# A change to a kernel

A Trainium2 kernel in raw Bass. Each change is traced through the code before it is run; then its result is given, and at the end why.

## The kernel

This version passes the check below. Parts that the changes do not touch are left out, as marked.

~~~python
from contextlib import ExitStack, contextmanager
from math import pi
import concourse.bass as bass
from concourse import mybir
F32 = mybir.dt.float32
BF16 = mybir.dt.bfloat16
U8 = mybir.dt.uint8
F8 = mybir.dt.float8e4
F16 = mybir.dt.float16
I32 = mybir.dt.int32
U32 = mybir.dt.uint32
ALU = mybir.AluOpType
ACT = mybir.ActivationFunctionType
AX = mybir.AxisListType.X
P = 128
# ... lines 16 to 28 left out
def gnn(nc, x, src, dst, edge_attr, edge_weight, node_type, node_vec, W1, b1, W2, b2, emb, adaptW, gamma, beta, out):
    N, H = x.shape
    E, R = edge_attr.shape
    G = emb.shape[1]
    NB = -(-N // P)
    LAST = N - (NB - 1) * P
    NP = NB * P
    SP_ = 125
    SPW = 112
    assert 0 < SPW < SP_ - 1
    ST = E // SP_
    assert SP_ * ST == E
    WD = H + 1 + G
    with ExitStack() as ctx:
        def sb(name, shape, dt=F32, c=ctx):
            return c.enter_context(nc.sbuf_tensor(name, shape, dt))
        def ps(name, shape, dt=F32, c=ctx):
            return c.enter_context(nc.psum_tensor(name, shape, dt))
# ... lines 47 to 53 left out
        def own_semaphores():
            before = nc.snapshot_sems()
            yield
            nc.all_engine_barrier()
            nc.clear_and_free_semaphores(nc.allocated_since(before))
# ... lines 59 to 68 left out
        GR = 2
        GB = P // GR
# ... lines 71 to 76 left out
        KG = NB * GR
# ... lines 78 to 92 left out
        assert SH * AL == P and ER * P - E <= HALO
# ... lines 94 to 96 left out
        assert AGAIN * WT == NWIN * WE - E and 0 <= AGAIN < P and WE <= E < NWIN * WE + 1
        assert 2 * W0 == ND and FILLED < W0
        assert ND % DG == 0 and DROP * HOME > SLOTS and QC * P == ND * GB and ND // 5 * 5 == ND and E % AL == 0 and ST % AL == 0
# ... lines 100 to 111 left out
        mult = sb("mult", [P, NB])
# ... lines 113 to 139 left out
        ones_w = sb("ones_w", [P, P], BF16)
# ... lines 141 to 152 left out
        def setup(edges_in, first_memsets):
# ... lines 154 to 156 left out
            with nc.Block() as block, ExitStack() as c:
                tp = ps("tp", [P, 512], c=c)
# ... lines 159 to 168 left out
                def _(dve):
# ... lines 170 to 180 left out
                    nc.vector.memset(ones_w[:, :], 1.0)
# ... lines 182 to 223 left out
        def adapted(block, c, emb_n, dst_n):
            eT = sb("eT", [G, 4 * P], c=c)
            pt = ps("pt", [G, 512], c=c)
            pq = ps("pq", [P, 512], c=c)
# ... lines 228 to 250 left out
            def copies(act):
                for n, (a, b) in enumerate(lots):
# ... lines 253 to 255 left out
                    nc.scalar.activation(eT[:, 0:(b - a) * P], pt[:, 0:(b - a) * P], ACT.Copy).then_inc(s_eTc, 1)
                    act.wait_ge(s_q, n + 1)
                    nc.scalar.activation(dst_n[:, a:b, H + 1:WD], pq[:, 0:(b - a) * G].rearrange("p (s g) -> p s g", g=G), ACT.Copy).then_inc(s_qc, 1)
# ... lines 259 to 277 left out
        def index_edges(pair_k, pair_b, zero, win, io_k, dst_sb, src_sb, ew, et, zt, s_edges, s_zt, s_zd, s_degT):
            with ExitStack() as c:
# ... lines 280 to 285 left out
                assert KP * 4 == NR and NT <= P and NG * 5 == PAIRS and QC >= 2 * KP // 2
# ... lines 287 to 294 left out
                ohhi = pair_b[0:SP_, :, :].rearrange("p n t -> p (n t)")[:, 0:NR * HI].rearrange("p (k h) -> p k h", h=HI)
                above = sb("i_above", [P, P], F32, c)
                cnt = sb("cnt", [P, QC], F32, c)
                upto = sb("i_upto", [P, QC], F32, c)
                bound_i = sb("bound_i", [P, QC], I32, c)
                bound = sb("bound", [P, QC], F32, c)
                at_f = sb("at_f", [P, QC], F32, c)
                at_u = sb("at_u", [P, QC], U32, c)
                at_i = sb("at_i", [P, 3, QC], I32, c)
                type_i = sb("i_typei", [P, 1], I32, c)
                type_f = sb("i_typef", [P, 1], F32, c)
                ohz = sb("i_ohz", [NT, 2, ZW], BF16, c)
                etT = sb("i_etT", [G, NT], F32, c)
                tab = sb("i_tab", [NT, 3, 2, G], BF16, c)
                f_i = sb("f_i", [P, QG, P], I32, c)
                lane = sb("lane", [P, QG, P], BF16, c)
                dl = sb("dl", [P, QG, P], F32, c)
                is_d = sb("is_d", [P, 2, QG, P], BF16, c)
                off = sb("off", [P, QG, P], F32, c)
                combo = sb("combo", [P, QG, P], BF16, c)
                degp = sb("degp", [P, QC, GR], F32, c)
                bad = sb("bad", [P, 3], F32, c)
# ... lines 317 to 323 stand in the diff
                s_eT, s_eTc, s_q, s_tab = sem("i_eT"), sem("i_eTc"), sem("i_q"), sem("i_tab")
                s_ohz, s_pz, s_pzc = sem("i_ohz"), sem("i_pz"), sem("i_pzc")
                s_st, s_key, s_cwr = sem("i_st"), sem("i_key"), sem("i_cwr")
                s_edge, s_at = sem("i_edge"), sem("i_at")
                s_near = [sem(f"i_near{g}") for g in range(NG)]
                s_ch, s_pair, s_tr, s_deg = sem("i_ch"), sem("i_pair"), sem("i_tr"), sem("i_deg")
                s_cp = [sem("i_cpb"), sem("i_cpk")]
                s_bad, s_badT = sem("i_bad"), sem("i_badT")
                s_z = sem("i_z")
                nodes_of = lambda n: range(2 * n, min(2 * n + 2, NB))
                with nc.Block() as block:
                    def copies(act):
                        for g in range(NG):
                            cols = slice(g * QG * P, (g + 1) * QG * P)
                            act.wait_ge(s_tr, g + 1)
                            for n, to in enumerate((pair_b, pair_k)):
                                nc.scalar.activation(to[:, cols, :], pP[:, n, 0:QG * P].unsqueeze(2).to_broadcast([P, QG * P, 2]),
                                                     ACT.Copy).then_inc(s_cp[n], 1)
                            for n in range(5 * g, 5 * g + 5):
                                act.wait_ge(s_pz, n + 1)
                                m = len(nodes_of(n))
                                got = pZ[:, n % 2, 0:m * 6 * G].rearrange("p (b t e g) -> p b t e g", t=3, e=2, g=G)
                                nc.scalar.activation(embp[:, 2 * n:2 * n + m, :, :], got[:, :, :, 0, :], ACT.Copy)
                                nc.scalar.activation(qp[:, 2 * n:2 * n + m, :, :], got[:, :, :, 1, :], ACT.Copy).then_inc(s_pzc, 1)
# ... lines 348 to 358 left out
                    def _(sp):
# ... lines 360 to 372 left out
                        with nc.allow_non_contiguous_dma(reason="a word per node"):
                            sp.dma_start(degT.rearrange("(c l d) -> l c d", l=P, d=GR), degp[:, :, :]).then_inc(s_degT, 16)
                        sp.wait_ge(s_st, 32)
                    @block.gpsimd
                    def _(pool):
                        nc.gpsimd.iota(io_i[:, :], pattern=[[1, P]], base=0, channel_multiplier=0).then_inc(s_io, 1)
                        nc.gpsimd.iota(type_i[:, :], pattern=[[0, 1]], base=0, channel_multiplier=1).then_inc(s_io, 1)
                        nc.gpsimd.iota(bound_i[:, :], pattern=[[GR * P, QC]], base=0, channel_multiplier=GR).then_inc(s_io, 1)
# ... lines 381 to 390 left out
                    def _(pe):
                        win.pe_start(pe)
                        for q in range(4):
                            pe.wait_ge(s_lo, q + 1)
                            for k in range(KP):
                                m = nc.tensor.matmul(pC[:, 0:QC], ohlo[:, q % 2, k, :], ohhi[:, q * KP + k, 0:QC],
# ... lines 397 to 399 left out
                        nc.tensor.matmul(pC[:, 64:64 + QC], above[:, :], cnt[:, :], start=True, stop=False)
                        nc.tensor.matmul(pC[:, 64:64 + QC], ones[:, :], upto[:, :], start=False, stop=True).then_inc(s_sum, 1)
                        pe.wait_ge(s_et, 16)
                        nc.tensor.transpose(pQ[0:G, 0:NT], et[:, 0, :], ident[0:NT, 0:NT]).then_inc(s_eT, 1)
                        pe.wait_ge(s_eTc, 1)
                        nc.tensor.matmul(pQ[0:NT, P:P + G], etT[:, :], awT[:, :]).then_inc(s_q, 1)
                        pe.wait_ge(s_tab, 1)
                        for g in range(NG):
# ... lines 408 to 415 left out
                            for n in range(5 * g, 5 * g + 5):
# ... lines 417 to 419 left out
                                for b in nodes_of(n):
                                    at = b * P - g * ZW
                                    m = nc.tensor.matmul(pZ[:, n % 2, (b % 2) * 6 * G:(b % 2 + 1) * 6 * G], ohz[:, g % 2, at:at + P],
# ... lines 423 to 427 left out
                    def _(dve):
# ... lines 429 to 446 left out
                        nc.vector.tensor_tensor(ohhi[:, :, :].rearrange("p k (a t) -> p k a t", t=2), twos(HI, NR),
                                                a2[:, 1, :, :].unsqueeze(2).to_broadcast([SP_, NR, HI // 2, 2]), ALU.is_equal)
                        for q in range(4):
                            if q >= 2:
                                dve.wait_ge(s_lof, q - 1)
                            nc.vector.tensor_tensor(ohlo[:, q % 2, :, :].rearrange("p k (a t) -> p k a t", t=2), twos(P, KP),
                                                    a2[:, 0, q * KP:(q + 1) * KP, :].unsqueeze(2).to_broadcast([SP_, KP, P // 2, 2]),
                                                    ALU.is_equal).then_inc(s_lo, 1)
                        dve.wait_ge(s_lof, 4)
                        nc.vector.tensor_copy(cnt[:, :], pC[:, 0:QC])
# ... lines 457 to 462 left out
                        nc.vector.tensor_scalar(at_f[:, :], pC[:, 64:64 + QC], -1.0, 0.0, ALU.add, ALU.max)
# ... lines 464 to 476 left out
                        nc.vector.tensor_copy(etT[:, :], pQ[0:G, 0:NT]).then_inc(s_eTc, 1)
                        def types(q):
# ... lines 479 to 484 left out
                            nc.vector.tensor_scalar(ohz[:, q % 2, 0:b - a], zt[:, q % 2, 0:b - a], type_f[0:NT, :], None, ALU.is_equal)
# ... lines 486 to 488 left out
                        nc.vector.tensor_copy(et[:, 1, :], pQ[0:NT, P:P + G])
# ... lines 490 to 501 left out
                        for g in range(NG):
# ... lines 503 to 509 left out
                            for d in range(GR):
                                step(nc.vector.tensor_scalar(is_d[:, d, :, :], dl[:, :, :], float(d), None, ALU.is_equal))
# ... lines 512 to 514 left out
                            for d in range(GR):
# ... lines 516 to 529 left out
        def edge_windows(c):
            CT = 8
            chunks = [(a, min(a + CT, WT)) for a in range(0, WT, CT)]
            pairs_of = lambda q: (chunks[q][1] - chunks[q][0]) // 2
            assert WT % CT == 0 and len(chunks) % 2 == 0
# ... lines 535 to 539 left out
            attrT = sb("w_attrT", [2 * R, CT // 2, P], F32, c)
            hid = sb("w_hid", [2 * H + 1, CT // 2, P], F32, c)
# ... lines 542 to 545 left out
            diag = sb("w_diag", [P, P], BF16, c)
            before = sb("w_before", [P, P], BF16, c)
            label = sb("w_label", [P, 1], F32, c)
# ... lines 549 to 552 left out
            off_b = sb("w_offb", [P, NB], BF16, c)
            ahead = sb("w_ahead", [P, 1], F32, c)
            meta = sb("w_meta", [P, WT, 3], F32, c)
            inv = sb("w_inv", [P, WT], F32, c)
            sx = sb("w_sx", [P, WT], F32, c)
            sxb = sb("w_sxb", [P, WT], BF16, c)
            dcol = sb("w_dcol", [P, 1], F32, c)
            home = sb("w_home", [P, WT], F32, c)
            rcol = sb("w_rcol", [P, 1], F32, c)
            io_s = sb("w_ios", [P, NB, WT], BF16, c)
            cont = sb("w_cont", [P, NB, WT], BF16, c)
            go_on = sb("w_goon", [P, WT], BF16, c)
            oh = sb("w_oh", [P, NB, WT], BF16, c)
            run = sb("w_run", [P, NB, WT], BF16, c)
            tot = sb("w_tot", [P, NB], BF16, c)
            to_here = sb("w_tohere", [P, P], BF16, c)
            rk = sb("w_rk", [P, NB, WT], BF16, c)
            rank = sb("w_rank", [P, WT], F32, c)
            rmax = sb("w_rmax", [P, 1], F32, c)
            pos = sb("w_pos", [P, WT], F32, c)
            slot = sb("w_slot", [P, WT], U32, c)
            pay = sb("w_pay", [P, WT, PW], F32, c)
# ... lines 575 to 581 stand in the diff
            s_pay, s_free = sem("w_pay"), sem("w_free")
            s_sc = [sem(f"w_sc{q}") for q in range(MC)]
            s_diag, s_lab, s_tot, s_off, s_offb, s_ch = sem("w_diag"), sem("w_lab"), sem("w_tot"), sem("w_off"), sem("w_offb"), sem("w_ch")
            s_pe, s_pool, s_sp = sem("w_pe"), sem("w_pool"), sem("w_sp")
            last_n = chunks[-1][1] - chunks[-1][0]
            def load_keys(sp, w):
                at = sp.value_load(block_at[0:1, bass.ds(w, 1)], min_val=0, max_val=E - WE)
                sp.wait_ge(s_kf, w + 1)
                sp.sem_inc(s_sp, 1)
                sp.dma_start(kwin[:, :], keyT[bass.ds(at, WE)].rearrange("(p j) -> p j", p=P)).then_inc(s_win, 16)
                sp.dma_start(cwin[:, :], cwT[bass.ds(at, WE)].rearrange("(p j) -> p j", p=P)).then_inc(s_win, 16)
                return at
            def load_attr(sp, w, at):
                sp.wait_ge(s_T, w * MC + MC)
                sp.sem_inc(s_sp, 1)
                sp.dma_start(attr[:, :, :], edge_attr[bass.ds(at, WE), :].rearrange("(p j) f -> p j f", p=P)).then_inc(s_attr, 16)
            def pool_start(pool):
                pool.wait_ge(s_init, 1)
                for n in range(last_n):
                    pool.dma_start(seed[n * P:(n + 1) * P, :], ones[:, 0:4]).then_inc(s_sc[MC - 1], 16)
                pool.wait_ge(s_sc[MC - 1], 16 * last_n)
                pool.sem_inc(s_free, MC - 1)
# ... lines 604 to 617 left out
                    if q or not released:
                        release(pool, w, q)
            def pool_end(pool):
                pool.wait_ge(s_sc[MC - 1], 16 * last_n * (NWIN + 1))
            def pe_start(pe):
                pe.sem_inc(s_T, MC)
                pe.sem_inc(s_h, 1)
                pe.sem_inc(s_g, 1)
            def transposes(pe, w, q):
                if q == 0:
                    pe.wait_ge(s_attr, w * 16 + 16)
                    pe.sem_inc(s_pe, 1)
                pe.wait_ge(s_aT, w * MC + q + 1)
                pe.sem_inc(s_pe, 1)
                for i in range(pairs_of(q)):
                    t = chunks[q][0] + 2 * i
                    x_ = nc.tensor.transpose(pT[0:2 * R, i * P:(i + 1) * P], attr[:, t:t + 2, :].rearrange("p t f -> p (t f)"), ident[:, :])
                x_.then_inc(s_T, 1)
            def hidden(pe, w, q):
                n = pairs_of(q)
                pe.wait_ge(s_aT, w * MC + q + 2)
                pe.wait_ge(s_hid, w * MC + q + 1)
# ... lines 640 to 668 stand in the diff
                                     ones[0:2 * H + 1, 0:1].to_broadcast([2 * H + 1, CT // 2 * P]), ACT.Copy).then_inc(s_hid, 1)
                act.wait_ge(s_hid, 1)
                act.sem_inc(s_aT, 1)
            def act_parts(act, w, n):
                if 1 <= n < MC + 1:
                    q = n - 1
                    m = pairs_of(q)
                    act.wait_ge(s_h, w * MC + q + 2)
                    act.wait_ge(s_g, w * MC + q + 1)
                    nc.scalar.activation(hid[0:2 * H, 0:m, :].rearrange("h t e -> h (t e)"), pH[0:2 * H, 0:m * P],
                                         ACT.Silu, bias=b1c2[:, :]).then_inc(s_hid, 1)
                if n < MC:
                    m = pairs_of(n)
                    act.wait_ge(s_T, w * MC + n + 1 + MC)
                    act.wait_ge(s_h, w * MC + n + 1)
                    nc.scalar.activation(attrT[:, 0:m, :].rearrange("r t e -> r (t e)"), pT[0:2 * R, 0:m * P],
                                         ACT.Copy).then_inc(s_aT, 1)
            def dve_start(dve):
                nc.vector.memset(pay[:, :, :], 0.0)
                nc.vector.memset(slot[:, :], 0)
                nc.vector.memset(go_on[:, :], 0.0)
# ... lines 690 to 694 left out
                nc.vector.tensor_scalar(to_here[:, :], above_b[:, :], last_p[:, :], None, ALU.add)
# ... lines 696 to 702 left out
            def fields(dve, w):
# ... lines 704 to 714 left out
                step(nc.vector.tensor_scalar(diag[:, :], ident_b[:, :], d_f[:, 0:1], None, ALU.mult))
                dve.sem_inc(s_diag, 1)
                nc.vector.tensor_tensor(label[:, :], held[:, :], d_f[:, WT - 1:WT], ALU.subtract)
                nc.vector.tensor_scalar(sx[:, :], f_i[:, 0, :], rcol[:, :], None, ALU.add)
                nc.vector.tensor_scalar(f_i[:, 4, :], f_i[:, 4, :], 16, None, ALU.logical_shift_right)
                nc.vector.tensor_tensor(go_on[:, 1:WT], d_f[:, 1:WT], d_f[:, 0:WT - 1], ALU.is_equal)
                nc.vector.tensor_scalar(same[:, :], d_f[:, :], d_f[:, 0:1], None, ALU.is_equal)
                step(nc.vector.tensor_tensor(ahead[:, :], d_f[:, WT - 1:WT], dcol[:, :], ALU.subtract))
                nc.vector.scalar_tensor_tensor(label[:, :], label[:, :], last_p[:, :], d_f[:, WT - 1:WT], ALU.mult, ALU.add)
                nc.vector.tensor_scalar(meta[:, :, 1:3], f_i[:, 2:4, :].rearrange("p c t -> p t c"), 1.0, None, ALU.add)
                nc.vector.tensor_copy(sxb[:, :], sx[:, :])
                nc.vector.scalar_tensor_tensor(base_e[:, :], f_i[:, 4, :], float(NB * DG * P - DG), d_f[:, :], ALU.mult, ALU.add)
                nc.vector.tensor_scalar(home[:, :], sx[:, :], HOME, -float(DG), ALU.mult, ALU.add)
                nc.vector.tensor_scalar(dcol[:, :], dcol[:, :], 1.0, None, ALU.add)
                nc.vector.tensor_tensor(dtop[:, :], dtop[:, :], ahead[:, :], ALU.max)
                step(nc.vector.tensor_copy(cont[:, :, :], go_on[:, :].unsqueeze(1).to_broadcast([P, NB, WT])))
                nc.vector.tensor_copy(held[:, :], d_f[:, WT - 1:WT])
                nc.vector.tensor_tensor(whole[:, :], d_f[:, 0:1], d_f[:, WT - 1:WT], ALU.is_equal)
                nc.vector.tensor_tensor(home[:, :], home[:, :], base_e[:, :], ALU.add)
                step(nc.vector.tensor_tensor(oh[:, :, :], io_s[:, :, :], sxb[:, :].unsqueeze(1).to_broadcast([P, NB, WT]), ALU.is_equal))
                assert step.n == 6
            def counts(dve, w):
                step = window_chain(dve, w, 6)
# ... lines 738 to 744 stand in the diff
                assert step.n == 9
            def ranks(dve, w, part):
                step = window_chain(dve, w, {1: 9, 2: 10, 3: 13}[part])
                if part == 1:
                    dve.wait_ge(s_offb, w + 1)
                    nc.vector.scalar_tensor_tensor(carry[:, :], off_b[:, :], whole[:, :], run[:, :, WT - 1], ALU.mult, ALU.add)
                    step(nc.vector.tensor_tensor(rk[:, :, :], off_b[:, :].unsqueeze(2).to_broadcast([P, NB, WT]),
                                                 same[:, :].unsqueeze(1).to_broadcast([P, NB, WT]), ALU.mult))
                if part == 2:
                    step(nc.vector.tensor_tensor(rk[:, :, :], rk[:, :, :], run[:, :, :], ALU.add))
                    step(nc.vector.tensor_tensor(rk[:, :, :], rk[:, :, :], oh[:, :, :], ALU.mult))
                    step(nc.vector.tensor_reduce(rank[:, :], rk[:, :, :].rearrange("p s j -> p j s"), AX, ALU.add))
                if part == 3:
                    nc.vector.tensor_reduce(rmax[:, :], rank[:, :], AX, ALU.max)
                    step(nc.vector.scalar_tensor_tensor(pos[:, :], rank[:, :], float(DG), home[:, :], ALU.mult, ALU.add))
                    step(nc.vector.tensor_tensor(rtop[:, :], rtop[:, :], rmax[:, :], ALU.max))
                    assert step.n == 15
            def rows_out(dve, w, q):
                a, b = chunks[q]
                step = window_chain(dve, w, 15 + q)
                dve.wait_ge(s_g, w * MC + q + 2)
                dve.wait_ge(s_free, w * MC + q + 1)
                nc.vector.tensor_copy(pay[:, a:b, H:PW], meta[:, a:b, :])
                nc.vector.tensor_copy(slot[:, a:b], pos[:, a:b])
                step(nc.vector.tensor_tensor(pay[:, a:b, 0:H], pG[:, q % 2, 0:(b - a) * H].rearrange("p (t f) -> p t f", f=H),
                                             meta[:, a:b, 0].unsqueeze(2).to_broadcast([P, b - a, H]), ALU.mult))
                dve.sem_inc(s_pay, 1)
            win = Windows()
# ... lines 773 to 779 stand in the diff
            win.act_start, win.act_parts = act_start, act_parts
            win.dve_start, win.fields, win.counts, win.ranks, win.rows_out = dve_start, fields, counts, ranks, rows_out
            return win
        def adjacency(win, pair_k, pair_b, zero, io_k, s_zd, s_degT):
            NBAT = 8
            PT = GB // NBAT
            OB = 8
            with ExitStack() as c:
                ohb = sb("ohb", [P, OB, PT, P], BF16, c)
                ohk = sb("ohk", [P, OB, PT, KG], BF16, c)
# ... lines 790 to 796 stand in the diff
                s_st = [sem("a_st0"), sem("a_st1")]
                with nc.Block() as block:
                    MARKS = 2 * NBAT
                    @block.sync
                    def _(sp):
                        at_zd = 16 * DG
                        with sp.Fori(0, FILLED) as w:
                            at_w = win.load_keys(sp, w)
                            win.load_attr(sp, w, at_w)
                            sp.wait_ge(s_zd, w * 32 + at_zd)
                            sp.sem_inc(s_clear, 1)
                            for n in range(2):
                                sp.dma_start(stretch(2 * w + DG + n), zero[:, :].unsqueeze(1)).then_inc(s_zd, 16)
                        sp.wait_ge(s_zd, 16 * (DG + 2 * FILLED))
                        sp.wait_ge(s_degT, 16)
                        node_in(sp, x_sb, x, s_node)
                        sp.dma_start(gb[:, 0, :], gamma.rearrange("(o n) -> o n", o=1).to_broadcast([P, H])).then_inc(s_node, 16)
                        sp.dma_start(gb[:, 1, :], beta.rearrange("(o n) -> o n", o=1).to_broadcast([P, H])).then_inc(s_node, 16)
                        with nc.allow_non_contiguous_dma(reason="a word per node"):
                            node_in(sp, mult.rearrange("p (b o) -> p b o", o=1), node_vec.rearrange("(n o) -> n o", o=1), s_node)
                            node_in(sp, z_sb.rearrange("p (b o) -> p b o", o=1), node_type.rearrange("(n o) -> n o", o=1), s_node)
                            sp.dma_start(deg[:, :], degT.rearrange("(b p) -> p b", p=P)).then_inc(s_degT, 16)
# ... lines 819 to 823 left out
                        sp.wait_ge(s_node, 16 * 8)
                    @block.gpsimd
                    def _(pool):
                        with pool.Fori(0, W0 - 1) as w:
                            pool.wait_ge(s_clear, w + 1)
                            def in_single(t):
                                pool.wait_ge(s_turn, w * MARKS + (10 + t * MARKS // WT))
                                pool.sem_inc(s_poolgo, 1)
                            win.scatter(pool, w, in_single)
                        win.release(pool, W0 - 1, 0)
                    @block.vector
                    def _(dve):
                        twos = lambda n: io_k[:, 0:n].rearrange("p (a t) -> p a t", t=2).unsqueeze(1).to_broadcast([P, PT, n // 2, 2])
                        def one_hots(D, b):
                            at = bass.ds(D * GB + b * PT, PT)
                            dve.wait_ge(s_grp, D * (2 * NBAT) + 2 * b + 2)
                            nc.vector.tensor_tensor(ohb[:, b % OB, :, :].rearrange("p q (a t) -> p q a t", t=2), twos(P),
                                                    pair_b[:, at, :].unsqueeze(2).to_broadcast([P, PT, P // 2, 2]), ALU.is_equal)
                            last = nc.vector.tensor_tensor(ohk[:, b % OB, :, :].rearrange("p q (a t) -> p q a t", t=2), twos(KG),
                                                           pair_k[:, at, :].unsqueeze(2).to_broadcast([P, PT, KG // 2, 2]), ALU.is_equal)
                            last.then_inc(s_oh, 1)
                        nc.vector.memset(seen[:, :], 0)
# ... lines 846 to 852 stand in the diff
                            for turn in range(MARKS):
                                one_hots(2 * w + turn // NBAT, turn % NBAT)
                                if turn == 0:
                                    win.fields(dve, w)
                                if turn == 3:
                                    win.counts(dve, w)
                                if 8 <= turn < 11:
                                    win.ranks(dve, w, turn - 7)
                                if 11 <= turn < 15:
                                    win.rows_out(dve, w, turn - 11)
                                if turn % NBAT == NBAT - 1:
                                    look(2 * w + turn // NBAT, 1 - turn // NBAT)
                        look(ND, 1)
                        n = NB * P // 4
                        dve.wait_ge(s_or, ND + 2)
                        while n % 2 == 0:
                            n //= 2
                            nc.vector.tensor_tensor(seen[:, 0:n], seen[:, 0:n], seen[:, n:2 * n], ALU.bitwise_or)
                            nc.vector.drain()
                        nc.vector.tensor_scalar(seen[:, 0:n], seen[:, 0:n], 4, HIGH_NIBBLES, ALU.logical_shift_right, ALU.bitwise_and)
                        nc.vector.drain()
                        nc.vector.tensor_reduce(many[:, :], seen[:, 0:n], AX, ALU.max)
                    @block.tensor
                    def _(pe):
                        pe.sem_inc(s_grp, 2 * OB)
                        def batch(D, b):
                            pe.wait_ge(s_oh, D * NBAT + b + 1)
                            pe.sem_inc(s_turn, 1)
                            for g in range(2):
# ... lines 882 to 888 stand in the diff
                            for turn in range(MARKS):
                                batch(2 * w + turn // NBAT, turn % NBAT)
                                if turn % 2 and turn // 2 < win.turns:
                                    win.pe_parts(pe, w, turn // 2)
                                if turn == 0:
                                    win.labels(pe, w)
                                if turn == 4:
                                    win.offsets(pe, w)
                        pe.sem_inc(s_turn, 2 * MARKS)
                    @block.scalar
# ... lines 899 to 905 stand in the diff
                                if n == 0:
# ... lines 907 to 916 stand in the diff
                            for u in range(2):
                                def parts(b):
                                    turn = u * NBAT + b
                                    if turn % 2 and turn // 2 < win.turns:
                                        win.act_parts(act, w, turn // 2)
                                    if turn == 4:
                                        win.act_offsets(act, w)
                                block_out(2 * w + u, u, w, parts)
                        for u in range(2):
                            act.wait_ge(s_st[u], 16 * (ND // 2 + 1))
        def split(dve, parts, rest, step):
            step(nc.vector.tensor_scalar(parts[0], rest, 1.0, None, ALU.mult))
            step(nc.vector.tensor_tensor(rest, rest, parts[0], ALU.subtract))
            step(nc.vector.tensor_scalar(parts[1], rest, 1.0, None, ALU.mult))
            step(nc.vector.tensor_tensor(parts[2], rest, parts[1], ALU.subtract))
        def layer_norm_parts(name, t, tmp):
            s_var, s_std = sem(name + "_var"), sem(name + "_std")
            wide = lambda a: a[:, :].unsqueeze(2).to_broadcast([P, NB, H])
            def vector(dve):
                nc.vector.tensor_reduce(s1[:, :], t, AX, ALU.add)
                nc.vector.drain()
# ... lines 938 to 953 left out
        def propagate(win, h_all):
            MD = 5
            NM = ND // MD
            assert NM * STEPS // 2 == PROP + 1 and NM % 2 == 0
            halves = [(0, 3), (3, 5)]
            H3 = 3 * H
            with ExitStack() as c:
# ... lines 961 to 970 left out
                pL = ps("pL", [P, 2, 512], c=c)
# ... lines 972 to 983 left out
                def iterations(eng, body, before=None, after=None):
# ... lines 985 to 988 left out
                    with eng.Fori(0, STEPS - 1) as k:
                        if before:
                            before(k)
# ... lines 992 to 995 left out
                    if before:
                        before(STEPS - 1)
# ... lines 998 to 1000 left out
                with nc.Block() as block:
                    @block.sync
                    def _(sp):
                        def body(it, D, v, w):
                            for q in range(MD):
                                sp.wait_ge(s_pz, it * MD + q + 1)
                                sp.sem_inc(s_spgo, 1)
                                sp.dma_start(adj[:, q, :], adjT[bass.ds(D + q, 1), :, :].rearrange("o p f -> p (o f)")).then_inc(s_A[q], 16)
# ... lines 1009 to 1020 left out
                        win.pool_end(pool)
                    @block.tensor
                    def _(pe):
                        pe.sem_inc(s_pz, MD)
                        def before(k):
                            pe.wait_ge(s_gp, k + 1)
                            pe.sem_inc(s_gone, 1)
                        def body(it, D, v, w):
                            piece = 0
                            for q in range(MD):
                                half = 0 if q < halves[0][1] else 1
                                o = q - halves[half][0]
                                pe.wait_ge(s_A[q], it * 16 + 16)
                                if o == 0:
                                    pe.wait_ge(s_upd[half], it + 1)
                                for a, b in cuts:
                                    pe.sem_inc(s_turn, 1)
                                    for n in range(a, b):
                                        x_ = nc.tensor.matmul(pL[:, half, o * H3:(o + 1) * H3], counts_of(q, n),
                                                              parts[:, n, :, :].rearrange("p t f -> p (t f)"), start=n == 0, stop=n == NB - 1)
                                    if b == NB:
                                        x_.then_inc(s_pz, 1)
# ... lines 1043 to 1049 stand in the diff
                                        win.offsets(pe, w)
                                    piece += 1
                        iterations(pe, body, before=before)
                    @block.scalar
                    def _(act):
                        act.wait_ge(s_dv, 1)
                        nc.scalar.activation(root[:, :], root[:, :], ACT.Sqrt).then_inc(s_ds, 1)
                        with act.Fori(W0, NWIN) as w:
                            for turn in range(win.turns):
                                win.act_parts(act, w, turn)
                                if turn == 2:
                                    win.act_offsets(act, w)
                    @block.vector
                    def _(dve):
                        nc.vector.tensor_scalar(root[:, :], deg[:, :], 1.0, None, ALU.add).then_inc(s_dv, 1)
                        nc.vector.memset(g_all[:, ND - 1, :], 0.0)
                        dve.wait_ge(s_ds, 1)
                        nc.vector.reciprocal(dinv[:, :], root[:, :])
                        nc.vector.drain()
                        nc.vector.tensor_scalar(dinv02[:, :], dinv[:, :], 1.0 - ALPHA, None, ALU.mult)
                        nc.vector.tensor_tensor(g_all[:, 0:NB, :], x_sb[:, :, :], wide(dinv[:, 0:NB], NB), ALU.mult)
                        nc.vector.drain()
# ... lines 1072 to 1077 left out
                        def update(it, D, step, half):
                            a, b = halves[half]
                            n = b - a
                            at = bass.ds(D + a, n)
# ... lines 1082 to 1090 left out
                        def body(it, D, v, w):
                            step = Chain(dve, s_ch, it * NCH)
                            if w is None:
                                update(it, D, step, 0)
                            elif v == 0:
# ... lines 1096 to 1100 left out
                                update(it, D, step, 0)
                                win.rows_out(dve, w, 1)
                            else:
                                win.rows_out(dve, w, 2)
                                update(it, D, step, 0)
                                win.rows_out(dve, w, 3)
                            update(it, D, step, 1)
                            assert step.n == NCH
# ... lines 1109 to 1113 left out
        def convolve(agg, dst_h, h_all, spare):
            with ExitStack() as c:
# ... lines 1116 to 1123 left out
                assert CUT[-1] == NB and NB % UN == 1
# ... lines 1125 to 1148 left out
                pG = ps("cG", [P, 3, 2, 512], c=c)
                pE = ps("cE", [P, 512], c=c)
                pO = ps("cO", [P, 512], c=c)
                banks = lambda a: a.rearrange("p (b j) w -> p b j w", b=2)
                g_of = lambda k: pG[:, k % 3, :, 0:QB * WD].rearrange("p b (j w) -> p b j w", w=WD)
                g_at = lambda k, j: pG[:, k % 3, j // QB, j % QB * WD:(j % QB + 1) * WD]
# ... lines 1155 to 1182 left out
                with nc.Block() as block:
# ... lines 1184 to 1236 left out
                    def _(dve):
                        dr = lambda i: nc.vector.drain()
                        def take_ends(S, u, first, turn):
                            dve.wait_ge(s_rows[u], turn * (16 * (ND // DG)) + 16 * (ND // DG))
# ... lines 1241 to 1261 left out
                        def spread(k, S_of):
# ... lines 1263 to 1265 left out
                            nc.vector.tensor_scalar(ohT[:, k % 2, 0:2 * n, :].rearrange("p m e -> p (m e)"), lanes[:, c_, 0:2 * n * P], idx[:, :], None,
                                                    ALU.is_equal).then_inc(s_ohT, 1)
# ... lines 1268 to 1270 left out
                        def sources(it, k, i):
# ... lines 1272 to 1275 left out
                            nc.vector.tensor_tensor(ohs[:, c_, 0:n, :].rearrange("p j (a t) -> p j a t", t=2), twos.unsqueeze(1).to_broadcast([P, n, P // 2, 2]),
                                                    sl2[:, u, CUT[c_]:CUT[c_ + 1], :].unsqueeze(2).to_broadcast([P, n, P // 2, 2]), ALU.is_equal).then_inc(s_oh, 1)
# ... lines 1278 to 1320 left out
                    def _(act):
                        nc.scalar.activation(tabp[:, :, :, W1c:WD], qp[:, :, :, :], ACT.Copy).then_inc(s_rdy, 1)
                        def load_cur(S, u):
                            nc.scalar.activation(cur[:, u, :, :], embp[:, bass.ds(S, 1), :, :].rearrange("p o t g -> p (o t) g"), ACT.Copy).then_inc(s_cur, 1)
                        def copy_lanes(S, first):
# ... lines 1326 to 1328 left out
                            nc.scalar.activation(lanesT[:, :], pLT[0:2 * NB, :], ACT.Copy).then_inc(s_LTc, 1)
# ... lines 1330 to 1342 left out
                        def body(it, k, i, last):
# ... lines 1344 to 1351 left out
                            nc.scalar.activation(es[:, k % 2, 0:w_es], pE[:, 0:w_es], ACT.Copy).then_inc(s_es, 1)
# ... lines 1353 to 1453 left out
        def order_flags(c):
            row = sb("o_row", [1, 4], F32, c)
            pT = ps("o_pT", [P, 512], c=c)
            s_tr = sem("o_tr")
            def beside(block, c_):
                @block.tensor
                def _(pe):
                    nc.tensor.transpose(pT[0:1, 0:P], rtop[:, :], ident[:, :]).then_inc(s_tr, 1)
                    nc.tensor.transpose(pT[0:1, P:2 * P], dtop[:, :], ident[:, :]).then_inc(s_tr, 1)
                    nc.tensor.transpose(pT[0:1, 2 * P:3 * P], many[:, :], ident[:, :]).then_inc(s_tr, 1)
            def behind(dve):
                dve.wait_ge(s_tr, 3)
                nc.vector.tensor_reduce(row[:, 3:4], pT[0:1, 2 * P:3 * P], AX, ALU.max)
                nc.vector.tensor_reduce(row[:, 0:1], pT[0:1, 0:P], AX, ALU.max)
                nc.vector.tensor_reduce(row[:, 2:3], pT[0:1, P:2 * P], AX, ALU.max)
# ... lines 1469 to 1556 left out
        def general_path():
            with ExitStack() as c:
# ... lines 1559 to 1566 left out
                diag, eq, dup = sb_("diag", [SP_, SP_]), sb_("eq", [SP_, SP_]), sb_("dup", [SP_, SP_])
# ... lines 1568 to 1570 left out
                pk, psum_rows, pa, ph, pg = (ps(n, [P, 512], F32, c) for n in ("pk", "psum_rows", "pa", "ph", "pg"))
# ... lines 1572 to 1578 left out
                def add_pass(name, table, W, key, other, messages):
# ... lines 1580 to 1593 left out
                    with nc.Block() as block:
# ... lines 1595 to 1614 left out
                        def _(dve):
                            with dve.Fori(0, ST) as t:
# ... lines 1617 to 1622 left out
                                step(nc.vector.tensor_scalar(diag[:, :], ident[0:SP_, 0:SP_], kf[:, :], None, ALU.mult))
                                dve.sem_inc(s_eq, 1)
                                dve.wait_ge(s_kt, t + 1)
                                step(nc.vector.tensor_scalar(eq[:, :], pk[0:SP_, 0:SP_], kf[:, :], None, ALU.is_equal))
# ... lines 1627 to 1643 left out
                                assert step.n == NV
                        @block.tensor
                        def _(pe):
                            with pe.Fori(0, ST) as t:
# ... lines 1648 to 1658 left out
                                nc.tensor.matmul(pk[0:SP_, 0:SP_], ones[0:SP_, 0:SP_], diag[:, :]).then_inc(s_kt, 1)
                                pe.wait_ge(s_msg, t + 1)
                                nc.tensor.matmul(psum_rows[0:SP_, 0:W], eq[:, :], rows[:, 0:W]).then_inc(s_sum, 1)
                        if messages:
# ... lines 1663 to 1669 left out
                            def _(act):
                                nc.scalar.activation(hid[:, :], ones[0:H + 1, 0:SP_], ACT.Copy).then_inc(s_hc, 1)
                                act.wait_ge(s_hc, 1)
                                with act.Fori(0, ST) as t:
                                    act.wait_ge(s_aT, t + 1)
                                    nc.scalar.activation(attrT[:, :], pa[0:R, 0:SP_], ACT.Copy).then_inc(s_aTc, 1)
# ... lines 1676 to 1756 left out
~~~

## The check

Each version is built for the chip and then run in the instruction-level simulator with its race detector on. The run must end, and the outputs must be finite and agree with the reference within bounds. A version can fail by a data race, a semaphore race, a deadlock, NaN or inf, wrong values, a read of memory that it has not written, or a refusal by the build. The simulator fills memory that was never written with NaN and refuses most reads of bytes that still belong to an earlier tile.

## Change 1, to the kernel above

~~~diff
--- before.py
+++ after.py
@@ -317,7 +317,8 @@
                 pair = ew
                 bad_row = ps("bad_row", [1, 512], c=c)
                 pP = ps("pP", [P, 2, 1024], BF16, c)
-                pC, pZ, pQ = win.pR, win.pG, win.pT
+                pC = ps("pC", [P, 512], c=c)
+                pZ, pQ = win.pG, win.pT
                 s_dst, s_src, s_ew, s_et = s_edges
                 s_io = sem("i_io")
                 s_lo, s_lof, s_cnt, s_pre, s_sum = sem("i_lo"), sem("i_lof"), sem("i_cnt"), sem("i_pre"), sem("i_sum")
@@ -575,7 +576,10 @@
             pT = ps("w_pT", [P, 512], c=c)
             pH = ps("w_pH", [P, 512], c=c)
             pG = ps("w_pG", [P, 2, 512], c=c)
-            pR = ps("w_pR", [P, 512], c=c)
+            GATES = CT // 2 * 2 * H
+            assert GATES + P <= 512 and GATES + NB <= 512
+            offs = pG[:, 0, GATES:GATES + NB]
+            labs = pG[:, 1, GATES:GATES + P]
             seed = dram("seed", [CT * P, 4])
             s_init, s_kf, s_win, s_attr = sem("w_init"), sem("w_kf"), sem("w_win"), sem("w_attr")
             s_T, s_aT, s_h, s_hid, s_g = sem("w_T"), sem("w_aT"), sem("w_h"), sem("w_hid"), sem("w_g")
@@ -640,29 +644,31 @@
                 pe.sem_inc(s_pe, 1)
                 nc.tensor.matmul(pH[0:2 * H, 0:n * P], w1T2[:, :],
                                  attrT[:, 0:n, :].rearrange("r t e -> r (t e)")).then_inc(s_h, 1)
-            def gates(pe, w, q):
+            def gates(pe, w, q, offsets_first):
                 pe.wait_ge(s_hid, w * MC + q + 2)
                 pe.wait_ge(s_pay, w * MC + q + 1)
                 pe.sem_inc(s_pe, 1)
+                if q == 0 and offsets_first:
+                    pe.wait_ge(s_offb, w + 1)
                 for i in range(pairs_of(q)):
                     x_ = nc.tensor.matmul(pG[:, q % 2, i * 2 * H:(i + 1) * 2 * H], hid[:, i, :], w2T2[:, :])
                 x_.then_inc(s_g, 1)
-            def pe_parts(pe, w, n):
+            def pe_parts(pe, w, n, offsets_first=True):
                 if 2 <= n < MC + 2:
-                    gates(pe, w, n - 2)
+                    gates(pe, w, n - 2, offsets_first)
                 if 1 <= n < MC + 1:
                     hidden(pe, w, n - 1)
                 if n < MC:
                     transposes(pe, w, n)
             def labels(pe, w):
                 pe.wait_ge(s_diag, w + 1)
-                nc.tensor.matmul(pR[:, P:2 * P], ones_w[:, :], diag[:, :]).then_inc(s_lab, 1)
+                nc.tensor.matmul(labs, ones_w[:, :], diag[:, :]).then_inc(s_lab, 1)
             def offsets(pe, w):
                 pe.wait_ge(s_tot, w + 1)
-                nc.tensor.matmul(pR[:, 0:NB], before[:, :], tot[:, :]).then_inc(s_off, 1)
+                nc.tensor.matmul(offs, before[:, :], tot[:, :]).then_inc(s_off, 1)
             def act_offsets(act, w):
                 act.wait_ge(s_off, w + 1)
-                nc.scalar.activation(off_b[:, :], pR[:, 0:NB], ACT.Copy).then_inc(s_offb, 1)
+                nc.scalar.activation(off_b[:, :], offs, ACT.Copy).then_inc(s_offb, 1)
             def act_start(act):
                 act.wait_ge(s_init, 1)
                 nc.scalar.activation(hid[:, :, :].rearrange("h t e -> h (t e)"),
@@ -738,7 +744,7 @@
                 flat = lambda a: a[:, :, :].rearrange("p s j -> p (s j)")
                 step(nc.vector.tensor_tensor_scan(flat(run), flat(cont), flat(oh), 0.0, ALU.mult, ALU.add))
                 dve.wait_ge(s_lab, w + 1)
-                nc.vector.scalar_tensor_tensor(before[:, :], pR[:, P:2 * P], label[:, :], to_here[:, :], ALU.is_equal, ALU.mult)
+                nc.vector.scalar_tensor_tensor(before[:, :], labs, label[:, :], to_here[:, :], ALU.is_equal, ALU.mult)
                 step(nc.vector.tensor_tensor(firsts[:, :], carry[:, :], run[:, :, WT - 1], ALU.subtract))
                 step(nc.vector.scalar_tensor_tensor(tot[:, :], firsts[:, :], last_p[:, :], run[:, :, WT - 1], ALU.mult, ALU.add))
                 dve.sem_inc(s_tot, 1)
@@ -773,7 +779,7 @@
             win.turns, win.chunks = MC + 2, MC
             win.io_s, win.rtop, win.dtop, win.pT = io_s, rtop, dtop, pT
             win.labels, win.act_offsets = labels, act_offsets
-            win.pG, win.pR = pG, pR
+            win.pG = pG
             win.load_keys, win.load_attr = load_keys, load_attr
             win.pool_start, win.scatter, win.release, win.pool_end = pool_start, scatter, release, pool_end
             win.pe_start, win.pe_parts, win.offsets = pe_start, pe_parts, offsets
@@ -790,7 +796,8 @@
                 adj = sb("adj", [P, 2, NB, P], U8, c)
                 words = lambda u: adj[:, u, :, :].rearrange("p s d -> p (s d)").bitcast(I32)
                 seen = sb("a_seen", [P, NB * P // 4], I32, c)
-                pA = ps("pA", [P, 2, 512], c=c)
+                BANKS = 4
+                pA = ps("pA", [P, BANKS, 512], c=c)
                 s_clear, s_turn, s_poolgo = sem("a_clear"), sem("a_turn"), sem("a_poolgo")
                 s_node, s_or = sem("a_node"), sem("a_or")
                 s_oh, s_grp, s_ev = sem("a_oh"), sem("a_grp"), sem("a_ev")
@@ -846,7 +853,7 @@
                         nc.vector.memset(words(1), 0)
                         nc.vector.drain().then_inc(s_or, 1)
                         def look(D, u):
-                            dve.wait_ge(s_ev, D * (2 * NBAT) + 2)
+                            dve.wait_ge(s_ev, D * (2 * NBAT) + BANKS)
                             dve.wait_ge(s_or, D + 1)
                             nc.vector.tensor_tensor(seen[:, :], seen[:, :], words(u), ALU.bitwise_or).then_inc(s_or, 1)
                         with dve.Fori(0, W0) as w:
@@ -882,7 +889,7 @@
                                 n = 2 * b + g
                                 pe.wait_ge(s_ev, D * (2 * NBAT) + n + 1)
                                 for j in range(PT // 2):
-                                    m = nc.tensor.matmul(pA[:, n % 2, j * KG:(j + 1) * KG], ohb[:, b % OB, g * (PT // 2) + j, :],
+                                    m = nc.tensor.matmul(pA[:, n % BANKS, j * KG:(j + 1) * KG], ohb[:, b % OB, g * (PT // 2) + j, :],
                                                          ohk[:, b % OB, g * (PT // 2) + j, :])
                                 m.then_inc(s_grp, 1)
                         with pe.Fori(0, W0) as w:
@@ -899,7 +906,7 @@
                     def _(act):
                         for u in range(2):
                             act.dma_start(adjT[u, :, 0:P], zero[:, 0:P // 2].bitcast(BF16)).then_inc(s_st[u], 16)
-                        act.sem_inc(s_ev, 2)
+                        act.sem_inc(s_ev, BANKS)
                         def block_out(D, u, it, parts):
                             for n in range(2 * NBAT):
                                 act.wait_ge(s_grp, D * (2 * NBAT) + n + 1 + 2 * OB)
@@ -907,10 +914,10 @@
                                     act.wait_ge(s_st[u], it * 16 + 16)
                                     act.wait_ge(s_or, D + 1)
                                 nc.scalar.activation(adj[:, u, :, n * PT:(n + 1) * PT].rearrange("p s (j d) -> p s j d", d=GR),
-                                                     pA[:, n % 2, 0:PT // 2 * KG].rearrange("p (j s d) -> p s j d", s=NB, d=GR), ACT.Copy).then_inc(s_ev, 1)
+                                                     pA[:, n % BANKS, 0:PT // 2 * KG].rearrange("p (j s d) -> p s j d", s=NB, d=GR), ACT.Copy).then_inc(s_ev, 1)
                                 if n % 2:
                                     parts(n // 2)
-                            act.wait_ge(s_ev, D * (2 * NBAT) + 2 * NBAT + 2)
+                            act.wait_ge(s_ev, D * (2 * NBAT) + 2 * NBAT + BANKS)
                             act.dma_start(adjT[bass.ds(D, 1), :, :].rearrange("o p f -> p (o f)"),
                                           adj[:, u, :, :].rearrange("p s d -> p (s d)").bitcast(BF16)).then_inc(s_st[u], 16)
                         with act.Fori(0, W0) as w:
@@ -1043,7 +1050,7 @@
                                     if w is not None and piece % 5 == 0 and piece // 5 < TURNS0:
                                         turn = piece // 5 + v * TURNS0
                                         if turn < win.turns:
-                                            win.pe_parts(pe, w, turn)
+                                            win.pe_parts(pe, w, turn, False)
                                     if w is not None and v == 0 and piece == 3:
                                         win.labels(pe, w)
                                     if w is not None and v == 0 and piece == 10:
~~~

### Trace

1. Hunks in order.
   - index_edges: `pC` becomes its own PSUM tensor `[P, 512]`; `pZ, pQ` stay on `win.pG, win.pT`.
   - edge_windows: `pR` goes; `offs` = pG bank 0, columns GATES to GATES+NB; `labs` = pG bank 1, columns GATES to GATES+P; an assert is added.
   - `gates` gains a wait on `s_offb` for q == 0 when `offsets_first`; `labels`, `offsets` and `act_offsets` use the new slices.
   - `counts` reads `labs`; `win.pR` is no longer exported.
   - adjacency: `pA` goes from 2 to 4 banks, with `n % BANKS` in `batch` and `block_out`, and matching `s_ev` constants in `look`, `block_out` and the initial `sem_inc`.
   - propagate: `pe_parts(..., False)`.

2. PSUM space. A partition has 8 banks of 2 KiB. The windows held pT 1, pH 1, pG 2, pR 1 = 5 and now hold 4. index_edges adds bad_row 1, pP (2*1024*2 bytes = 4096) 2, pC 1: 4+4 = 8. Before it was 5+3 = 8. adjacency: 4+4 = 8, where it was 7. propagate prints pL at 2, so 6 plus any unprinted tensor, one bank fewer than before. No printed total passes 8.

3. Column layout. CT = 8, so GATES = 4*2*H = 8H. `gates` writes `i * 2 * H:(i + 1) * 2 * H` for i = 0..3, ending exactly at 8H. `labs` ends at 8H+128 <= 512 by the assert, which holds for H <= 48. H is not printed; 2H+1 partitions bound it below 64, and `pL` with three H3 slices bounds it to 9H <= 512, H <= 56. Only 49 to 56 would trip the assert. Columns are disjoint.

4. Does `first_mm` harm a neighbour in the bank? The Trainium skill's PSUM page says that it clears bits over the bank and quadrants, not data. Every matmul into pG within the windows is a single one with nothing to accumulate, so whether labels precede or follow gates data, the values stay. The four gates matmuls of one bank already rest on that.

5. The sharper question is a collision: PE writing a bank while ACT or DVE reads other columns of it. The PSUM page says even disjoint columns collide, so each bank needs full ordering. Bank 1 in adjacency, window w:
   - PE turn 0, `labels`: `pe.wait_ge(s_diag, w + 1)`. DVE increments it in `fields(w)`, after `rows_out(w-1, 3)`, whose pG read is under `step` before `sem_inc(s_pay)`. So the bank's last DVE read precedes the write.
   - DVE turn 3, `counts` reads `labs` after `s_lab >= w+1`.
   - PE's next bank 1 write is gates(1) at turn 7. Its own `s_pay` wait concerns older rows_out, not counts. But `offsets` at turn 4 waits `s_tot >= w+1`, incremented after two steps that follow the `before` instruction on the in-order DVE. Gates(1) comes later on PE, so it is ordered.

6. Bank 0 in adjacency.
   - PE turn 4, `offsets` waits `s_tot >= w+1`; rows_out(w-1, 2) precedes that on DVE.
   - ACT reads `offs` after `s_off >= w+1`, then increments `s_offb`.
   - PE turn 5, pe_parts(2) runs gates(0): the new `pe.wait_ge(s_offb, w + 1)` stands before its matmuls, so ACT's read is done.
   - DVE rows_out(w, 0) waits `s_g`, after gates(0), so it cannot overlap ACT's read. Gates(2) follows rows_out(0) through the unchanged `s_pay` wait.
   - Window 0 needs s_offb 1, window W0-1 needs W0: one increment per window, so the counts agree.

7. Can the new wait hang PE at turn 5? ACT reaches `act_offsets` at u = 0, b = 4, after copy n = 9. That needs batch 4, issued by PE at turn 4, plus `s_off` from the same turn. ACT's earlier parts, at turns 1 and 3, need transposes 0 and 1 and hidden 0, all on PE by turn 3, and `s_g >= w*MC+1`, which is met by `pe_start` for w = 0 and by earlier gates later. Nothing needs gates(0). DVE's counts at turn 3 needs only labels. No cycle.

8. propagate with False. `pe_parts` for turn 2 comes at piece 10 if TURNS0 is 3 or more, before `offsets` in the same piece. Six turns (rows_out 0..3 gives MC = 4) over two values of v require TURNS0 >= 3. PE: gates(0), then offsets on bank 0. Waiting for s_offb there would have hung; it is off.
   - ACT reads `offs` after act_parts(2). The next PE write to bank 0 is gates(2), waiting `s_hid >= w*MC+4`; with the initial 1, that is act_parts(3)'s Silu, behind act_offsets on ACT, which is a strict FIFO. Ordered.
   - DVE rows_out(0) uses `pos`, produced after ranks part 1, which waits `s_offb >= w+1`. So neither PE's offs write nor ACT's read overlaps it. The call of rows_out(0) is in unprinted lines, but its chain base 15 stands after ranks.
   - Offsets(w) against rows_out(w-1, 2): `s_tot` again.
   - Bank 1: labels at piece 3, offsets at piece 10, gates(1) at turn 3, hence at piece 15 or in v = 1. Counts is done by `s_tot`.

9. pA over four banks. PE waits `s_ev >= D*16+n+1` with 4 initial: for D=0, n=0..3 pass at once; n=4 needs 5, so copy 0 of bank 0 is done. D=1, n=0 needs 17, so 13 copies, number 12, bank 0. 16 is a multiple of 4, so the mapping is steady. Last D: n = 15 needs copy 11 of that block, bank 3.
   `block_out` ends on D*16+16+4: all 16 copies. `look(D)` waits D*16+4: all copies through block D-1, the one it reads. `look(ND, 1)` waits ND*16+4, the final total. For D=0 it reads the memset `words(1)`.

10. Does PE's longer lead break another reuse? DVE reuses ohb after `s_grp`, raised by PE's own matmuls. pT and pH reuse is held by `s_aT` and `s_hid`, `hid` by `s_g`. Pool's `s_turn` waits are lower bounds and cannot hang on an earlier arrival; scatter's own waits are not printed.

11. Remaining operands. `pC` is written by the accumulating matmuls before `cnt` reads it, with the same columns as before. `counts` has one PSUM input, `labs`, beside two SBUF ones. `offs` and `labs` are 2-D slices of P partitions, fitting [P, NB] and [P, P] matmul outputs. No printed line still names pR. index_edges' reads of pG through pZ stand in an earlier Block than adjacency's first labels.

12. Weighing. The riskiest new access is PE's gates(0) write into bank 0 beside ACT's read of `offs`. In adjacency `s_offb` closes it, and in propagate the program order plus `s_hid` for gates(2). Remaining doubt is the unprinted H and the unprinted calls in propagate. The forecast is a pass.

Verdict before the run: it passes the check (chance of passing: 86 in 100).

### Result

The version passed the check. It also gave the right result on a Trainium2 chip.

## Why change 1 passed

A near version failed with a data race:

~~~text
RaceCondition: Single-core race (core 0)
READ(adj) without proper synchronization with prior op WRITE(adj) which is Activation instruction #126, but this READ is only synchronized with Activation instructions through #125.
Prior Instruction I-2365 : ACT Activation wait:S[a_grp]>=R[Activation_tmp_2362] out=[dt.uint8@adj_set+6384:[[12544, 128], [128, 49], [1, 8]]] in=[dt.float32@pA_set+1024:[[2048, 128], [2, 49], [98, 4], [1, 2]], 0, 1, 0] func=ActivationFunctionType.Copy  update:S[a_ev]++1
[cut]
~~~

From that version to this one:

~~~diff
--- before.py
+++ after.py
@@ -854,5 +854,5 @@
                         nc.vector.drain().then_inc(s_or, 1)
                         def look(D, u):
-                            dve.wait_ge(s_ev, D * (2 * NBAT) + 2)
+                            dve.wait_ge(s_ev, D * (2 * NBAT) + BANKS)
                             dve.wait_ge(s_or, D + 1)
                             nc.vector.tensor_tensor(seen[:, :], seen[:, :], words(u), ALU.bitwise_or).then_inc(s_or, 1)
~~~

`act.sem_inc(s_ev, BANKS)` now starts the count at 4. Each block adds 2 * NBAT = 16 copies, so all copies through block D-1 are complete at D*16 + 4. `look(D, u)` reads the `adj` half that block D-1 filled, and `D * (2 * NBAT) + BANKS` waits for exactly that value. The rule comes from the code: a wait for all copies up to a point, on a counter that starts at 4, must carry the same 4.

The near version kept `+ 2`. That lets `look` pass after 16D - 2 copies, leaving copies n = 14 and n = 15 of block D-1 free to land during the read. The message names the first of the two, n = 14: the write starts at `adj_set+6384`, which is 49*128 = 6272 for u = 1 plus 112 = 14 * 8, and its input is `pA_set+1024`, bank 2 = 14 % 4. The read was synchronised only through #125, one short of #126. The one changed line removes it.

The other `s_ev` uses agree with the 4: the PE wait `n + 1` reaches copy n - 4, which used the same bank `n % BANKS`, and `block_out` waits for all 16 copies of its block before its DMA. The chip result is reported separately from the simulator pass.

The trace in hindsight. The forecast was right. Step 9 decided it: it recounted `s_ev` with 4 initial increments and found `look` waiting for "all copies through block D-1". That is the place where the near version broke, although step 12 named the `gates(0)` write beside the `offs` read as the riskiest.

Step 7 is false in "DVE's counts at turn 3 needs only labels". On the same DVE queue `one_hots` for turns 0 to 3 comes first and waits on `s_grp`, and `win.fields` comes at turn 0. Those `s_grp` waits are met by the initial 16 or by groups of the block before, so no cycle follows.

The unprinted H and the unprinted calls in `propagate` were open; the pass settles them for this build and run. Step 11's Block order rests on call lines left out.

To carry over. When the number of PSUM buffers in a rotation changes and its semaphore is primed with that number, check every wait on that semaphore, including those on engines that do not touch the buffers, such as `look` here.
